# Rotated quarter loop: MLP layers moved inside the next quarter's tiles, look-ups packed into two tiles, index prefetch moved to the scalar engine's queue

A Trainium2 kernel in raw Bass, reviewed for correctness before it was run.

## The reference

~~~python
import numpy as np
import jax
import jax.numpy as jnp
def _softmax(x, axis=-1):
    return jax.nn.softmax(x, axis=axis)
def _gelu(x):
    return jax.nn.gelu(x, approximate=True)
def _silu(x):
    return jax.nn.silu(x)
def _sigmoid(x):
    return jax.nn.sigmoid(x)
def _layernorm(x, axis=-1, eps=1e-05):
    m = jnp.mean(x, axis=axis, keepdims=True)
    v = jnp.var(x, axis=axis, keepdims=True)
    return (x - m) / jnp.sqrt(v + eps)
def _scatter_add(tgt, idx, src, axis=0):
    return tgt.at[idx].add(src)
def _segment_sum(src, seg, n):
    return jax.ops.segment_sum(src, seg, n)
kernel_name = 'mk_dlrm_tower_d1_rec_r8_8ade28'
def setup_inputs(seed: int=0):
    np.random.seed(seed)
    _w = jnp.asarray
    def _rec_inputs():
        import jax
        import jax.numpy as jnp
        _tk = jax.random.key(seed)
        ids = jnp.stack([jax.random.randint(jax.random.fold_in(_tk, 200 + f), (2048,), 0, v, jnp.int32) for f, v in enumerate([1000, 1000, 1250, 12500, 1000, 12500, 125000, 12500, 1000, 1000, 12500, 12500, 1250, 1000, 1250, 1250, 1250, 1000, 1250, 12500, 1250, 1000, 1250, 1000, 12500, 1250])], axis=1)
        tbl_0 = 0.05 * jax.random.normal(jax.random.fold_in(_tk, 500 + 0), (1000, 128), jnp.float32)
        tbl_1 = 0.05 * jax.random.normal(jax.random.fold_in(_tk, 500 + 1), (1000, 128), jnp.float32)
        tbl_2 = 0.05 * jax.random.normal(jax.random.fold_in(_tk, 500 + 2), (1250, 128), jnp.float32)
        tbl_3 = 0.05 * jax.random.normal(jax.random.fold_in(_tk, 500 + 3), (12500, 128), jnp.float32)
        tbl_4 = 0.05 * jax.random.normal(jax.random.fold_in(_tk, 500 + 4), (1000, 128), jnp.float32)
        tbl_5 = 0.05 * jax.random.normal(jax.random.fold_in(_tk, 500 + 5), (12500, 128), jnp.float32)
        tbl_6 = 0.05 * jax.random.normal(jax.random.fold_in(_tk, 500 + 6), (125000, 128), jnp.float32)
        tbl_7 = 0.05 * jax.random.normal(jax.random.fold_in(_tk, 500 + 7), (12500, 128), jnp.float32)
        tbl_8 = 0.05 * jax.random.normal(jax.random.fold_in(_tk, 500 + 8), (1000, 128), jnp.float32)
        tbl_9 = 0.05 * jax.random.normal(jax.random.fold_in(_tk, 500 + 9), (1000, 128), jnp.float32)
        tbl_10 = 0.05 * jax.random.normal(jax.random.fold_in(_tk, 500 + 10), (12500, 128), jnp.float32)
        tbl_11 = 0.05 * jax.random.normal(jax.random.fold_in(_tk, 500 + 11), (12500, 128), jnp.float32)
        tbl_12 = 0.05 * jax.random.normal(jax.random.fold_in(_tk, 500 + 12), (1250, 128), jnp.float32)
        tbl_13 = 0.05 * jax.random.normal(jax.random.fold_in(_tk, 500 + 13), (1000, 128), jnp.float32)
        tbl_14 = 0.05 * jax.random.normal(jax.random.fold_in(_tk, 500 + 14), (1250, 128), jnp.float32)
        tbl_15 = 0.05 * jax.random.normal(jax.random.fold_in(_tk, 500 + 15), (1250, 128), jnp.float32)
        tbl_16 = 0.05 * jax.random.normal(jax.random.fold_in(_tk, 500 + 16), (1250, 128), jnp.float32)
        tbl_17 = 0.05 * jax.random.normal(jax.random.fold_in(_tk, 500 + 17), (1000, 128), jnp.float32)
        tbl_18 = 0.05 * jax.random.normal(jax.random.fold_in(_tk, 500 + 18), (1250, 128), jnp.float32)
        tbl_19 = 0.05 * jax.random.normal(jax.random.fold_in(_tk, 500 + 19), (12500, 128), jnp.float32)
        tbl_20 = 0.05 * jax.random.normal(jax.random.fold_in(_tk, 500 + 20), (1250, 128), jnp.float32)
        tbl_21 = 0.05 * jax.random.normal(jax.random.fold_in(_tk, 500 + 21), (1000, 128), jnp.float32)
        tbl_22 = 0.05 * jax.random.normal(jax.random.fold_in(_tk, 500 + 22), (1250, 128), jnp.float32)
        tbl_23 = 0.05 * jax.random.normal(jax.random.fold_in(_tk, 500 + 23), (1000, 128), jnp.float32)
        tbl_24 = 0.05 * jax.random.normal(jax.random.fold_in(_tk, 500 + 24), (12500, 128), jnp.float32)
        tbl_25 = 0.05 * jax.random.normal(jax.random.fold_in(_tk, 500 + 25), (1250, 128), jnp.float32)
        _rk = jax.random.fold_in(_tk, 7)
        r_dense_x = -0.000514642 + 1.00011 * jax.random.normal(jax.random.fold_in(_rk, 101), (2048, 128), jnp.float32)
        W_top1 = 0.0456912 * jax.random.normal(jax.random.fold_in(_tk, 801), (479, 512), jnp.float32)
        W_top2 = 0.0441942 * jax.random.normal(jax.random.fold_in(_tk, 802), (512, 256), jnp.float32)
        W_top3 = 0.0625 * jax.random.normal(jax.random.fold_in(_tk, 803), (256, 1), jnp.float32)
        b_top1 = jnp.zeros((512,), jnp.float32)
        b_top2 = jnp.zeros((256,), jnp.float32)
        return (r_dense_x, ids, tbl_0, tbl_1, tbl_2, tbl_3, tbl_4, tbl_5, tbl_6, tbl_7, tbl_8, tbl_9, tbl_10, tbl_11, tbl_12, tbl_13, tbl_14, tbl_15, tbl_16, tbl_17, tbl_18, tbl_19, tbl_20, tbl_21, tbl_22, tbl_23, tbl_24, tbl_25, W_top1, b_top1, W_top2, b_top2, W_top3)
    r_dense_x, ids, tbl_0, tbl_1, tbl_2, tbl_3, tbl_4, tbl_5, tbl_6, tbl_7, tbl_8, tbl_9, tbl_10, tbl_11, tbl_12, tbl_13, tbl_14, tbl_15, tbl_16, tbl_17, tbl_18, tbl_19, tbl_20, tbl_21, tbl_22, tbl_23, tbl_24, tbl_25, W_top1, b_top1, W_top2, b_top2, W_top3 = _rec_inputs()
    def _L0_rec_setup():
        import jax, jax.numpy as jnp
        import numpy as np
        F = 26
        D = 128
        B = 2048
        _TRIU_I, _TRIU_J = np.triu_indices(F + 1, k=1)
        _TRIU_I = jnp.asarray(_TRIU_I)
        _TRIU_J = jnp.asarray(_TRIU_J)
        key = jax.random.key(seed)
        k1, k2 = jax.random.split(key)
        sparse_x = jax.random.normal(k1, (B, F, D), dtype=jnp.float32)
        dense_x = jax.random.normal(k2, (B, D), dtype=jnp.float32)
        return {'sparse_x': sparse_x, 'dense_x': dense_x}
    _L0_rec_all = _L0_rec_setup()
    _L0_rec_in = {k: v for k, v in _L0_rec_all.items() if k in ()}
    del _L0_rec_all
    return {'r_dense_x': r_dense_x, 'ids': ids, 'tbl_0': tbl_0, 'tbl_1': tbl_1, 'tbl_2': tbl_2, 'tbl_3': tbl_3, 'tbl_4': tbl_4, 'tbl_5': tbl_5, 'tbl_6': tbl_6, 'tbl_7': tbl_7, 'tbl_8': tbl_8, 'tbl_9': tbl_9, 'tbl_10': tbl_10, 'tbl_11': tbl_11, 'tbl_12': tbl_12, 'tbl_13': tbl_13, 'tbl_14': tbl_14, 'tbl_15': tbl_15, 'tbl_16': tbl_16, 'tbl_17': tbl_17, 'tbl_18': tbl_18, 'tbl_19': tbl_19, 'tbl_20': tbl_20, 'tbl_21': tbl_21, 'tbl_22': tbl_22, 'tbl_23': tbl_23, 'tbl_24': tbl_24, 'tbl_25': tbl_25, 'W_top1': W_top1, 'b_top1': b_top1, 'W_top2': W_top2, 'b_top2': b_top2, 'W_top3': W_top3}
def reference(r_dense_x, ids, tbl_0, tbl_1, tbl_2, tbl_3, tbl_4, tbl_5, tbl_6, tbl_7, tbl_8, tbl_9, tbl_10, tbl_11, tbl_12, tbl_13, tbl_14, tbl_15, tbl_16, tbl_17, tbl_18, tbl_19, tbl_20, tbl_21, tbl_22, tbl_23, tbl_24, tbl_25, W_top1, b_top1, W_top2, b_top2, W_top3):
    import jax
    import jax.numpy as jnp
    def _L0_rec_ref(sparse_x, dense_x):
        import jax, jax.numpy as jnp
        import numpy as np
        F = 26
        D = 128
        B = 2048
        _TRIU_I, _TRIU_J = np.triu_indices(F + 1, k=1)
        _TRIU_I = jnp.asarray(_TRIU_I)
        _TRIU_J = jnp.asarray(_TRIU_J)
        combined = jnp.concatenate([sparse_x, dense_x[:, None, :]], axis=1)
        interact = jnp.einsum('bfd,bgd->bfg', combined, combined)
        return interact[:, _TRIU_I, _TRIU_J]
    e = jnp.stack([tbl_0[ids[:, 0]], tbl_1[ids[:, 1]], tbl_2[ids[:, 2]], tbl_3[ids[:, 3]], tbl_4[ids[:, 4]], tbl_5[ids[:, 5]], tbl_6[ids[:, 6]], tbl_7[ids[:, 7]], tbl_8[ids[:, 8]], tbl_9[ids[:, 9]], tbl_10[ids[:, 10]], tbl_11[ids[:, 11]], tbl_12[ids[:, 12]], tbl_13[ids[:, 13]], tbl_14[ids[:, 14]], tbl_15[ids[:, 15]], tbl_16[ids[:, 16]], tbl_17[ids[:, 17]], tbl_18[ids[:, 18]], tbl_19[ids[:, 19]], tbl_20[ids[:, 20]], tbl_21[ids[:, 21]], tbl_22[ids[:, 22]], tbl_23[ids[:, 23]], tbl_24[ids[:, 24]], tbl_25[ids[:, 25]]], axis=1)
    z = _L0_rec_ref(e, r_dense_x)
    z = z.reshape(z.shape[0], -1)
    h = jnp.concatenate([z, r_dense_x], axis=1)
    h = jnp.maximum(h @ W_top1 + b_top1, 0.0)
    h = jnp.maximum(h @ W_top2 + b_top2, 0.0)
    y = h @ W_top3
    return y
_drawn_inputs = setup_inputs
def setup_inputs(seed=0):
    import zlib
    import numpy as np
    out = dict(_drawn_inputs(seed))
    spreads = {'b_top1': (0.0, 0.1), 'b_top2': (0.0, 0.1)}
    factors = {}
    for name, (base, spread) in spreads.items():
        noise = np.random.default_rng([zlib.crc32(name.encode()), seed]).standard_normal(out[name].shape)
        drawn = base * np.exp(spread * noise) if base else spread * noise
        out[name] = jnp.asarray(drawn.astype(out[name].dtype))
    for name, factor in factors.items():
        out[name] = (out[name] * factor).astype(out[name].dtype)
    return out
~~~

## The kernel before

This version passed the check below.

~~~python
from contextlib import ExitStack
import numpy as np
import concourse.bass as bass
from concourse import mybir
F32 = mybir.dt.float32
F32R = mybir.dt.float32r
F16 = mybir.dt.float16
I32 = mybir.dt.int32
ALU = mybir.AluOpType
ACT = mybir.ActivationFunctionType
P = 128
BATCH = 2048
DIM = 128
TABLES = 26
NF = TABLES + 1
QUARTERS = 4
TILES = 4
QCOLS = TILES * P
HID1, HID2 = 512, 256
ONE_HOT = [0, 1, 4, 8, 9, 13]
ONE_HOT_ROWS = 1000
GATHERED = [f for f in range(TABLES) if f not in ONE_HOT]
FEATURES = ONE_HOT + GATHERED + [TABLES]
NO = len(ONE_HOT)
NG = len(GATHERED)
CHUNKS = 8
CROWS = ONE_HOT_ROWS // CHUNKS
OH_BUFS = 3 if NO % 3 == 0 else 4
DVE_AHEAD = OH_BUFS - 1
RAW_BUFS = 3
SBLK = 4
GROUPS = P // SBLK
T_UNITS = [(a, min(8, NG - a)) for a in range(0, NG, 8)]
G_UNITS = 4
G_PER_UNIT = GROUPS // G_UNITS
UNITS = len(T_UNITS) + G_UNITS
HALF_G = 2 * GROUPS
NK = (NF - 1) // 2
ZCOLS = NF + NK
IROWS = 9
PCHUNK = IROWS * NK
PCHUNKS = NF // IROWS
HALF = QCOLS // 2
MLP_USES = HID1 // P + HID2 // P + 1
LEAD = 4
DVE_UNIT = 1
def chunks_in(t):
    return list(range(NO * CHUNKS * (t - 1) // (TILES - 1), NO * CHUNKS * t // (TILES - 1)))
def chunks_due(n, products):
    return LEAD + products * (n - LEAD) // GROUPS
def reads(tile, u):
    act = [v for v in range(u + 1) if v != DVE_UNIT]
    dve = [v for v in range(u + 1) if v == DVE_UNIT or v >= len(T_UNITS)]
    return (UNITS - 1) * tile + len(act), (G_UNITS + 1) * tile + len(dve)
FPAD = 32
def pair_rows():
    rows = []
    for i in range(NF):
        for k in range(1, NK + 1):
            a, b = sorted((FEATURES[i], FEATURES[(i + k) % NF]))
            rows.append(a * (NF - 1) - a * (a - 1) // 2 + b - a - 1)
    return np.array(rows + list(range(len(rows), len(rows) + DIM)))
def dlrm(nc, dense_cols, ids, ids_rows, tables, w1, b1, w2, b2, w3, out):
    with ExitStack() as ctx:
        def sb(name, shape, dt=F32):
            return ctx.enter_context(nc.sbuf_tensor(name, shape, dt))
        def ps(name, shape):
            return ctx.enter_context(nc.psum_tensor(name, shape, F32))
        def sem(name):
            return ctx.enter_context(nc.semaphore(name))
        tab_hi = sb("tab_hi", [P, NO, CHUNKS, DIM], F32R)
        tab_lo = sb("tab_lo", [P, NO, CHUNKS, DIM], F32R)
        looked_up = sb("looked_up", [P, 2, NO, QCOLS])
        rows = sb("rows", [P, TILES, NG, DIM])
        ct = sb("ct", [P, 2, GROUPS, SBLK, FPAD])
        z = sb("z", [P, 2, NF, HALF_G])
        pairs = sb("pairs", [PCHUNK, PCHUNKS, QCOLS])
        dense_t = sb("dense_t", [P, BATCH])
        h1 = sb("h1", [P, HID1 // P, HALF])
        h2 = sb("h2", [P, HID2 // P, HALF])
        w1_sb = sb("w1_sb", [P, PCHUNKS + 1, HID1])
        w2_sb = sb("w2_sb", [P, HID1 // P, HID2])
        w3_sb = sb("w3_sb", [P, HID2 // P])
        b1_sb = sb("b1_sb", [P, HID1 // P])
        b2_sb = sb("b2_sb", [P, HID2 // P])
        one_hot = sb("one_hot", [CROWS, OH_BUFS, QCOLS], F32R)
        small = sb("small", [33, BATCH // 2])
        ids16 = small[0:NO, :].bitcast(F16)
        y = small[32:33, 0:HALF]
        zero = sb("zero", [P, 1])
        pick = sb("pick", [NO, NO, CROWS], F16)
        row_no_i = sb("row_no_i", [P, CHUNKS], I32)
        row_no = sb("row_no", [P, CHUNKS])
        ident = sb("ident", [P, P])
        idx = sb("idx", [P, TILES, TABLES], I32)
        raw = z[:].rearrange("p h f g -> p (h f g)")[:, 0:RAW_BUFS * CHUNKS * DIM].rearrange(
            "p (r n) -> p r n", r=RAW_BUFS)
        ids_int = ct[0:NO, 0].rearrange("p g s f -> p (g s f)")[:, 0:BATCH].bitcast(I32)
        ring = [ps(f"ring{r}", [P, 2, 512]) for r in range(2)]
        spread_ids = ps("spread_ids", [P, 512])
        table_out = ps("table_out", [P, 512])
        mlp = [ps(f"mlp{r}", [P, 512]) for r in range(2)]
        z_dram = nc.dram_tensor("z_dram", [2, SBLK, 32, ZCOLS, HALF_G], F32, kind="Internal").ap()
        idx_loaded = [sem(f"idx_loaded{t}") for t in range(TILES)]
        dense_loaded = sem("dense_loaded")
        gathered = [sem(f"gathered{t}") for t in range(TILES)]
        ids_loaded = sem("ids_loaded")
        ids_converted = sem("ids_converted")
        raw_loaded = [sem(f"raw_loaded{r}") for r in range(RAW_BUFS)]
        hi_made = sem("hi_made")
        lo_made = sem("lo_made")
        cleared = sem("cleared")
        consts_made = sem("consts_made")
        row_no_made = sem("row_no_made")
        zero_made = sem("zero_made")
        padding_made = sem("padding_made")
        weights_loaded = sem("weights_loaded")
        ids_spread = sem("ids_spread")
        one_hot_made = sem("one_hot_made")
        one_hot_used = sem("one_hot_used")
        table_read = sem("table_read")
        placed = sem("placed")
        ring_filled = sem("ring_filled")
        ring_read_act = sem("ring_read_act")
        ring_read_dve = sem("ring_read_dve")
        z_stored = [sem(f"z_stored{h}") for h in range(2)]
        pairs_loaded = [sem(f"pairs_loaded{h}") for h in range(2)]
        mlp_filled = sem("mlp_filled")
        mlp_read = sem("mlp_read")
        y_stored = sem("y_stored")
        settled = sem("settled")
        block = ctx.enter_context(nc.Block())
        def settle(eng):
            eng.sem_inc(settled, 1)
        def rows_read(q, t):
            return UNITS * (q * TILES + t) + len(T_UNITS)
        def table_rows(f):
            return tables[f].rearrange("(p c) d -> p (c d)", c=CHUNKS)
        def issued_before(n, chunks):
            return min(p for p in range(GROUPS + 1) if chunks_due(len(chunks), p) > n)
        def transposed_unit(t, u):
            first, n = T_UNITS[u]
            dst = ct[:, t % 2].rearrange("p g s f -> p f s g")[:, NO + first:NO + first + n]
            src = ring[(UNITS * t + u) % 2][:].rearrange("p b n -> p (b n)")[:, 0:n * P]
            return dst, src.rearrange("p (k s g) -> p k s g", k=n, s=SBLK)
        def gram_view(r, s):
            return ring[r][32 * s:32 * s + NF, :, 0:4 * SBLK * NF].rearrange(
                "p b (g s f) -> p b g s f", g=4, s=SBLK)[:, :, :, s, :]
        def z_view(t, gu, s):
            at = (t % 2) * GROUPS + gu * G_PER_UNIT
            return z[32 * s:32 * s + NF, t // 2, :, at:at + G_PER_UNIT].rearrange(
                "p f (b g) -> p b g f", b=2)
        @block.sync
        def _(sp):
            def load_idx(q, t):
                sp.dma_start(idx[:, t, :], ids[bass.ds((q * TILES + t) * P, P), :]).then_inc(idx_loaded[t], 16)
            def load_next(q, t):
                sp.wait_ge(gathered[t], 16 * NG * (q + 1))
                settle(sp)
                load_idx(q + 1, t)
            def regroup(q, t):
                h = t // 2
                by_act, by_dve = reads(q * TILES + t, UNITS - 1)
                sp.wait_ge(ring_read_act, by_act)
                settle(sp)
                sp.wait_ge(ring_read_dve, by_dve)
                settle(sp)
                sp.wait_ge(mlp_filled, MLP_USES * (2 * q + h) + 1)
                settle(sp)
                dst = z_dram[h].rearrange("s i j g -> (s i) j g")
                sp.dma_start(dst[:, 0:NF, :], z[:, h, :, :]).then_inc(z_stored[h], 16)
                sp.dma_start(dst[:, NF:ZCOLS, :], z[:, h, 0:NK, :]).then_inc(z_stored[h], 16)
                sp.wait_ge(z_stored[h], 32 * (q + 2))
                settle(sp)
                for c in range(PCHUNKS):
                    for s in range(SBLK):
                        src = bass.AP(z_dram.tensor, z_dram[h, s, c * IROWS, c * IROWS + 1, 0:1].offset,
                                      [[(ZCOLS + 1) * HALF_G, IROWS], [HALF_G, NK], [1, HALF_G]])
                        at = (h * SBLK + s) * HALF_G
                        sp.dma_start(pairs[:, c, at:at + HALF_G], src).then_inc(pairs_loaded[h], 16)
            def store_y(q, h):
                sp.wait_ge(mlp_read, MLP_USES * (2 * q + h + 1) + 1)
                settle(sp)
                dst = out[bass.ds(q * QCOLS + h * HALF, HALF), :].rearrange("(t s g) o -> o s t g", t=2, s=SBLK)
                sp.dma_start(dst, y.rearrange("o (s t g) -> o s t g", s=SBLK, t=2)).then_inc(y_stored, 16)
            sp.sem_inc(y_stored, 16)
            for h in range(2):
                sp.sem_inc(z_stored[h], 32)
            load_idx(0, 0)
            sp.dma_start(ids_int, ids_rows).then_inc(ids_loaded, 16)
            for t in range(1, TILES):
                load_idx(0, t)
            for k, f in enumerate(ONE_HOT):
                if k == RAW_BUFS:
                    sp.dma_start(dense_t[:], dense_cols).then_inc(dense_loaded, 16)
                if k >= RAW_BUFS:
                    sp.wait_ge(lo_made, k - RAW_BUFS + 1)
                sp.dma_start(raw[0:CROWS, k % RAW_BUFS, :], table_rows(f)).then_inc(raw_loaded[k % RAW_BUFS], 16)
            for dst, src in (
                (w1_sb[0:PCHUNK, 0:PCHUNKS, :], w1[0:PCHUNK * PCHUNKS, :].rearrange("(c p) n -> p c n", p=PCHUNK)),
                (w1_sb[:, PCHUNKS, :], w1[PCHUNK * PCHUNKS:PCHUNK * PCHUNKS + DIM, :]),
                (w2_sb[:], w2.rearrange("(c p) n -> p c n", p=P)),
                (w3_sb[:], w3),
                (b1_sb[:], b1),
                (b2_sb[:], b2),
            ):
                sp.dma_start(dst, src).then_inc(weights_loaded, 16)
            with sp.Fori(0, QUARTERS - 1) as q:
                for t in range(TILES):
                    load_next(q, t)
                    if t % 2:
                        regroup(q, t)
                    if t == 2:
                        store_y(q, 0)
                store_y(q, 1)
            regroup(QUARTERS - 1, 1)
            store_y(QUARTERS - 1, 0)
            regroup(QUARTERS - 1, TILES - 1)
            store_y(QUARTERS - 1, 1)
            sp.wait_ge(y_stored, 16 * (2 * QUARTERS + 1))
        @block.gpsimd
        def _(pool):
            pool.memset(ident[:], 0.0).then_inc(cleared, 1)
            pool.memset(pick[:], 0.0).then_inc(cleared, 1)
            pool.iota(row_no_i[:], [[1, CHUNKS]], base=0, channel_multiplier=CHUNKS).then_inc(consts_made, 1)
            pool.wait_ge(cleared, 2)
            pool.affine_select(out=ident[:], in_=ident[:], compare_op=ALU.not_equal, fill=1.0, base=0,
                               pattern=[[-1, P]], channel_multiplier=1).then_inc(consts_made, 1)
            pool.affine_select(out=pick[:], in_=pick[:], compare_op=ALU.not_equal, fill=1.0, base=0,
                               pattern=[[-1, NO], [0, CROWS]], channel_multiplier=1).then_inc(consts_made, 1)
            def gather(t):
                for s, f in enumerate(GATHERED):
                    pool.indirect_dma_start(
                        rows[:, t, s, :], None, tables[f],
                        bass.IndirectOffsetOnAxis(ap=idx[:, t, f:f + 1], axis=0)).then_inc(gathered[t], 16)
            for t in range(TILES):
                pool.wait_ge(idx_loaded[t], 16)
                gather(t)
            with pool.Fori(1, QUARTERS) as q:
                for t in range(TILES):
                    pool.wait_ge(ring_filled, rows_read(q - 1, t))
                    pool.wait_ge(idx_loaded[t], 16 * (q + 1))
                    settle(pool)
                    gather(t)
        @block.tensor
        def _(pe):
            def spread(q, k):
                pe.wait_ge(one_hot_made, CHUNKS * (q * NO + k))
                settle(pe)
                pe.matmul(spread_ids[0:CROWS, :], pick[:, k, :], ids16[:, bass.ds(q * QCOLS, QCOLS)],
                          start=True, stop=True).then_inc(ids_spread, 1)
            def look_up(q, k, c):
                if c == CHUNKS - 2 and k + 1 < NO:
                    spread(q, k + 1)
                pe.wait_ge(one_hot_made, CHUNKS * (q * NO + k) + c + 1)
                if c == 0:
                    pe.wait_ge(table_read, q * NO + k)
                hot = one_hot[:, (k * CHUNKS + c) % OH_BUFS, :]
                pe.matmul(table_out[:], tab_hi[0:CROWS, k, c, :], hot, start=(c == 0), stop=False)
                pe.matmul(table_out[:], tab_lo[0:CROWS, k, c, :], hot, start=False,
                          stop=(c == CHUNKS - 1)).then_inc(one_hot_used, 1)
            def ring_free(q, t, u):
                if isinstance(q, int) and q * TILES + t == 0 and u < 2:
                    return
                by_act, by_dve = reads(q * TILES + t, u - 2) if u >= 2 else reads(q * TILES + t - 1, UNITS + u - 2)
                v = (u - 2) % UNITS
                if v != DVE_UNIT:
                    pe.wait_ge(ring_read_act, by_act)
                if v == DVE_UNIT or v >= len(T_UNITS):
                    pe.wait_ge(ring_read_dve, by_dve)
            def tile(q, t, chunks):
                if chunks and chunks[0] == 0:
                    spread(q + 1, 0)
                pe.wait_ge(gathered[t], 16 * NG * (q + 1))
                for u, (first, n) in enumerate(T_UNITS):
                    r = (UNITS * t + u) % 2
                    ring_free(q, t, u)
                    for i in range(n):
                        mm = pe.transpose(ring[r][:, i // 4, (i % 4) * P:(i % 4 + 1) * P],
                                          rows[:, t, first + i, :], ident[:])
                    mm.then_inc(ring_filled, 1)
                done = 0
                def look_ups(due):
                    nonlocal done
                    while chunks and done < due:
                        look_up(q + 1, *divmod(chunks[done], CHUNKS))
                        done += 1
                look_ups(chunks_due(len(chunks), 0))
                for gu in range(G_UNITS):
                    u = len(T_UNITS) + gu
                    r = (UNITS * t + u) % 2
                    if gu == 0:
                        pe.wait_ge(placed, q * TILES + t + 1)
                        by_act, by_dve = reads(q * TILES + t, len(T_UNITS) - 1)
                        pe.wait_ge(ring_read_act, by_act)
                        pe.wait_ge(ring_read_dve, by_dve)
                    ring_free(q, t, u)
                    for i in range(G_PER_UNIT):
                        g = gu * G_PER_UNIT + i
                        left = ct[:, t % 2, g].rearrange("p s f -> p (s f)")
                        right = ct[:, t % 2, g, :, 0:NF]
                        n = SBLK * NF
                        mm = pe.matmul(ring[r][:, i // 4, (i % 4) * n:(i % 4 + 1) * n], left, right,
                                       start=True, stop=True)
                        if i == G_PER_UNIT - 1:
                            mm.then_inc(ring_filled, 1)
                        look_ups(chunks_due(len(chunks), g + 1))
            def mlp_layers(q, h):
                used = MLP_USES * (2 * q + h)
                n1, n2 = HID1 // P, HID2 // P
                def bank(j):
                    pe.wait_ge(mlp_read, used + j if h + j else MLP_USES * 2 * q + 1)
                    return mlp[(h * MLP_USES + j) % 2]
                pe.wait_ge(pairs_loaded[h], 16 * PCHUNKS * SBLK * (q + 1))
                here = slice(h * HALF, (h + 1) * HALF)
                dense_half = dense_t[:, bass.ds(q * QCOLS + h * HALF, HALF)].rearrange(
                    "p (t s g) -> p s t g", t=2, s=SBLK)
                for m in range(n1):
                    acc = bank(m)
                    cols = slice(m * P, (m + 1) * P)
                    for c in range(PCHUNKS):
                        pe.matmul(acc[:, 0:HALF], w1_sb[0:PCHUNK, c, cols], pairs[:, c, here],
                                  start=(c == 0), stop=False)
                    pe.matmul(acc[:, 0:HALF], w1_sb[:, PCHUNKS, cols], dense_half,
                              start=False, stop=True).then_inc(mlp_filled, 1)
                for m in range(n2):
                    acc = bank(n1 + m)
                    for c in range(n1):
                        if m == 0:
                            pe.wait_ge(mlp_read, used + c + 2)
                        mm = pe.matmul(acc[:, 0:HALF], w2_sb[:, c, m * P:(m + 1) * P], h1[:, c, :],
                                       start=(c == 0), stop=(c == n1 - 1))
                    mm.then_inc(mlp_filled, 1)
                acc = bank(n1 + n2)
                for c in range(n2):
                    pe.wait_ge(mlp_read, used + n1 + c + 2)
                    mm = pe.matmul(acc[0:1, 0:HALF], w3_sb[:, c:c + 1], h2[:, c, :],
                                   start=(c == 0), stop=(c == n2 - 1))
                mm.then_inc(mlp_filled, 1)
            pe.sem_inc(mlp_filled, 1)
            pe.wait_ge(consts_made, 3)
            pe.wait_ge(ids_converted, 1)
            spread(0, 0)
            for k in range(NO):
                pe.wait_ge(lo_made, k + 1)
                for c in range(CHUNKS):
                    look_up(0, k, c)
            pe.wait_ge(padding_made, 2)
            tile(0, 0, [])
            pe.wait_ge(weights_loaded, 16 * 6)
            with pe.Fori(0, QUARTERS - 1) as q:
                for t in range(1, TILES):
                    tile(q, t, chunks_in(t))
                    if t == 2:
                        mlp_layers(q, 0)
                tile(q + 1, 0, [])
                mlp_layers(q, 1)
            for t in range(1, TILES):
                tile(QUARTERS - 1, t, [])
                if t >= 2:
                    mlp_layers(QUARTERS - 1, t - 2)
        @block.scalar
        def _(act):
            def read_table(q, k):
                act.wait_ge(one_hot_used, CHUNKS * (q * NO + k + 1))
                settle(act)
                act.copy(looked_up[:, q % 2, k, :], table_out[:]).then_inc(table_read, 1)
            def tile(q, t, chunks):
                slot = ct[:, t % 2].rearrange("p g s f -> p f s g")
                last = [(k, chunks.index(k * CHUNKS + CHUNKS - 1)) for k in range(NO)
                        if k * CHUNKS + CHUNKS - 1 in chunks]
                act.wait_ge(table_read, NO * (q + 1))
                if not (isinstance(q, int) and q * TILES + t == 0):
                    act.wait_ge(ring_filled, rows_read(q, t - 1))
                settle(act)
                for k in range(NO):
                    act.copy(slot[:, k], looked_up[:, q % 2, k, t * P:(t + 1) * P].rearrange(
                        "p (s g) -> p s g", s=SBLK))
                act.copy(slot[:, NF - 1], dense_t[:, bass.ds((q * TILES + t) * P, P)].rearrange(
                    "p (s g) -> p s g", s=SBLK)).then_inc(placed, 1)
                for u in range(len(T_UNITS)):
                    if u != DVE_UNIT:
                        act.wait_ge(ring_filled, UNITS * (q * TILES + t) + u + 1)
                        act.copy(*transposed_unit(t, u)).then_inc(ring_read_act, 1)
                for gu in range(G_UNITS):
                    u = len(T_UNITS) + gu
                    for k, n in last:
                        if issued_before(n, chunks) // G_PER_UNIT == gu:
                            read_table(q + 1, k)
                    act.wait_ge(ring_filled, UNITS * (q * TILES + t) + u + 1)
                    if gu == 0 and t % 2 == 0:
                        act.wait_ge(z_stored[t // 2], 32 * (q + 1))
                    act.copy(z_view(t, gu, 0), gram_view((UNITS * t + u) % 2, 0))
                    act.copy(z_view(t, gu, 1), gram_view((UNITS * t + u) % 2, 1)).then_inc(ring_read_act, 1)
                for k, n in last:
                    if issued_before(n, chunks) == GROUPS:
                        read_table(q + 1, k)
            def mlp_layers(q, h):
                used = MLP_USES * (2 * q + h)
                n1, n2 = HID1 // P, HID2 // P
                for j in range(n1 + n2):
                    act.wait_ge(mlp_filled, used + j + 2)
                    dst, bias = (h1[:, j, :], b1_sb[:, j:j + 1]) if j < n1 else (h2[:, j - n1, :],
                                                                                 b2_sb[:, j - n1:j - n1 + 1])
                    act.activation(dst, mlp[(h * MLP_USES + j) % 2][:, 0:HALF], ACT.Relu, bias=bias).then_inc(
                        mlp_read, 1)
                act.wait_ge(mlp_filled, used + MLP_USES + 1)
                act.wait_ge(y_stored, 16 * (2 * q + h + 1))
                act.copy(y, mlp[(h * MLP_USES + n1 + n2) % 2][0:1, 0:HALF]).then_inc(mlp_read, 1)
            act.sem_inc(mlp_read, 1)
            act.wait_ge(ids_loaded, 16)
            act.copy(ids16, ids_int).then_inc(ids_converted, 1)
            for k in range(NO):
                act.wait_ge(raw_loaded[k % RAW_BUFS], 16 * (k // RAW_BUFS + 1))
                act.copy(tab_hi[0:CROWS, k].rearrange("p c d -> p (c d)"), raw[0:CROWS, k % RAW_BUFS, :]).then_inc(
                    hi_made, 1)
                if k >= 1:
                    read_table(0, k - 1)
            act.wait_ge(lo_made, NO)
            act.wait_ge(zero_made, 1)
            act.copy(z[:].rearrange("p h f g -> p (h f g)"), zero[:].broadcast_to([P, 2 * NF * HALF_G])).then_inc(
                padding_made, 1)
            read_table(0, NO - 1)
            act.wait_ge(padding_made, 2)
            act.wait_ge(dense_loaded, 16)
            tile(0, 0, [])
            act.wait_ge(weights_loaded, 16 * 6)
            with act.Fori(0, QUARTERS - 1) as q:
                for t in range(1, TILES):
                    tile(q, t, chunks_in(t))
                    if t == 2:
                        mlp_layers(q, 0)
                tile(q + 1, 0, [])
                mlp_layers(q, 1)
            for t in range(1, TILES):
                tile(QUARTERS - 1, t, [])
                if t >= 2:
                    mlp_layers(QUARTERS - 1, t - 2)
        @block.vector
        def _(dve):
            def compare(q, k, c):
                if c == 0:
                    dve.wait_ge(ids_spread, q * NO + k + 1)
                if not (isinstance(q, int) and q * NO + k == 0 and c < OH_BUFS):
                    dve.wait_ge(one_hot_used, CHUNKS * (q * NO + k) + c - OH_BUFS + 1)
                dve.tensor_scalar(one_hot[:, (k * CHUNKS + c) % OH_BUFS, :], spread_ids[0:CROWS, :], row_no[0:CROWS, c:c + 1],
                                  None, ALU.is_equal).then_inc(one_hot_made, 1)
            def read_unit(q, t, gu):
                u = len(T_UNITS) + gu
                dve.wait_ge(ring_filled, UNITS * (q * TILES + t) + u + 1)
                if gu == 0 and t % 2 == 0:
                    dve.wait_ge(z_stored[t // 2], 32 * (q + 1))
                dve.tensor_copy(z_view(t, gu, 2), gram_view((UNITS * t + u) % 2, 2))
                dve.tensor_copy(z_view(t, gu, 3), gram_view((UNITS * t + u) % 2, 3)).then_inc(ring_read_dve, 1)
            def read_transposed(q, t):
                dve.wait_ge(ring_filled, UNITS * (q * TILES + t) + DVE_UNIT + 1)
                dve.tensor_copy(*transposed_unit(t, DVE_UNIT)).then_inc(ring_read_dve, 1)
            def tile(q, t, chunks):
                after = [chunks_due(len(chunks), (gu + 1) * G_PER_UNIT - 1) + 2 for gu in range(G_UNITS)]
                for n, chunk in enumerate(chunks):
                    compare(q + 1, *divmod(chunk, CHUNKS))
                    if n == DVE_AHEAD:
                        read_transposed(q, t)
                    if n in after:
                        read_unit(q, t, after.index(n))
                if not chunks:
                    read_transposed(q, t)
                for gu in range(G_UNITS):
                    if not chunks or after[gu] >= len(chunks):
                        read_unit(q, t, gu)
            dve.wait_ge(consts_made, 3)
            dve.tensor_copy(row_no[:], row_no_i[:]).then_inc(row_no_made, 1)
            dve.memset(zero[:], 0.0).then_inc(zero_made, 1)
            dve.wait_ge(row_no_made, 1)
            for k in range(NO):
                dve.wait_ge(hi_made, k + 1)
                dve.tensor_tensor(tab_lo[0:CROWS, k].rearrange("p c d -> p (c d)"), raw[0:CROWS, k % RAW_BUFS, :],
                                  tab_hi[0:CROWS, k].rearrange("p c d -> p (c d)").bitcast(F32),
                                  ALU.subtract).then_inc(lo_made, 1)
                for c in range(CHUNKS):
                    compare(0, k, c)
                if k == 0:
                    dve.wait_ge(ids_converted, 1)
                    dve.memset(ct[:, :, :, :, NF:FPAD], 0.0).then_inc(padding_made, 1)
            dve.wait_ge(padding_made, 2)
            tile(0, 0, [])
            with dve.Fori(0, QUARTERS - 1) as q:
                for t in range(1, TILES):
                    tile(q, t, chunks_in(t))
                tile(q + 1, 0, [])
            for t in range(1, TILES):
                tile(QUARTERS - 1, t, [])
def kernel(**inputs):
    import concourse.bacc as bacc
    from concourse.bass_utils import run_bass_kernel_spmd
    nc = bacc.Bacc("TRN2", target_bir_lowering=False, num_devices=1)
    ids = np.asarray(inputs["ids"])
    arrays = {name: np.asarray(inputs[name]) for name in
              ["W_top2"] + [f"tbl_{f}" for f in range(TABLES)]}
    arrays["ids"] = ids
    arrays["ids_rows"] = ids.T[ONE_HOT]
    arrays["dense_cols"] = np.asarray(inputs["r_dense_x"]).T
    arrays["W_top1"] = np.asarray(inputs["W_top1"])[pair_rows()]
    for name in ("b_top1", "b_top2", "W_top3"):
        arrays[name] = np.asarray(inputs[name]).reshape(-1, P).T
    feed, aps = {}, {}
    for name, a in arrays.items():
        a = np.ascontiguousarray(a)
        feed[f"in_{name}"] = a
        aps[name] = nc.dram_tensor(f"in_{name}", a.shape, mybir.dt.from_np(a.dtype), kind="ExternalInput").ap()
    out = nc.dram_tensor("out", (BATCH, 1), F32, kind="ExternalOutput").ap()
    dlrm(nc, aps["dense_cols"], aps["ids"], aps["ids_rows"], [aps[f"tbl_{f}"] for f in range(TABLES)],
         aps["W_top1"], aps["b_top1"], aps["W_top2"], aps["b_top2"], aps["W_top3"], out)
    return run_bass_kernel_spmd(nc, [feed], core_ids=[0]).results[0]["out"]
~~~

## The change

The change rotates the quarter loop by two tiles, so that one trip runs tiles 2 and 3 of a quarter and tiles 0 and 1 of the next. In the loop, each half-quarter's MLP runs in a tile of the next quarter, between that tile's transposes and its Gram products, which gives the regrouping through DRAM time to finish. The 48 one-hot look-ups of a quarter are spread over tiles 2 and 3, 24 each. Index rows are prefetched by the scalar engine's DMA queue once the tile's gathers are consumed, and the scalar engine now evacuates transposes before placing the looked-up rows.

~~~diff
--- before.py
+++ after.py
@@ -44,9 +44,9 @@
 MLP_USES = HID1 // P + HID2 // P + 1
 LEAD = 4
 DVE_UNIT = 1
 def chunks_in(t):
-    return list(range(NO * CHUNKS * (t - 1) // (TILES - 1), NO * CHUNKS * t // (TILES - 1)))
+    return list(range(NO * CHUNKS * (t - 2) // 2, NO * CHUNKS * (t - 1) // 2))
 def chunks_due(n, products):
     return LEAD + products * (n - LEAD) // GROUPS
 def reads(tile, u):
     act = [v for v in range(u + 1) if v != DVE_UNIT]
@@ -151,14 +151,8 @@
             return z[32 * s:32 * s + NF, t // 2, :, at:at + G_PER_UNIT].rearrange(
                 "p f (b g) -> p b g f", b=2)
         @block.sync
         def _(sp):
-            def load_idx(q, t):
-                sp.dma_start(idx[:, t, :], ids[bass.ds((q * TILES + t) * P, P), :]).then_inc(idx_loaded[t], 16)
-            def load_next(q, t):
-                sp.wait_ge(gathered[t], 16 * NG * (q + 1))
-                settle(sp)
-                load_idx(q + 1, t)
             def regroup(q, t):
                 h = t // 2
                 by_act, by_dve = reads(q * TILES + t, UNITS - 1)
                 sp.wait_ge(ring_read_act, by_act)
@@ -185,12 +179,12 @@
                 sp.dma_start(dst, y.rearrange("o (s t g) -> o s t g", s=SBLK, t=2)).then_inc(y_stored, 16)
             sp.sem_inc(y_stored, 16)
             for h in range(2):
                 sp.sem_inc(z_stored[h], 32)
-            load_idx(0, 0)
+            sp.dma_start(idx[:, 0, :], ids[0:P, :]).then_inc(idx_loaded[0], 16)
             sp.dma_start(ids_int, ids_rows).then_inc(ids_loaded, 16)
             for t in range(1, TILES):
-                load_idx(0, t)
+                sp.dma_start(idx[:, t, :], ids[t * P:(t + 1) * P, :]).then_inc(idx_loaded[t], 16)
             for k, f in enumerate(ONE_HOT):
                 if k == RAW_BUFS:
                     sp.dma_start(dense_t[:], dense_cols).then_inc(dense_loaded, 16)
                 if k >= RAW_BUFS:
@@ -204,17 +198,14 @@
                 (b1_sb[:], b1),
                 (b2_sb[:], b2),
             ):
                 sp.dma_start(dst, src).then_inc(weights_loaded, 16)
+            regroup(0, 1)
             with sp.Fori(0, QUARTERS - 1) as q:
-                for t in range(TILES):
-                    load_next(q, t)
-                    if t % 2:
-                        regroup(q, t)
-                    if t == 2:
-                        store_y(q, 0)
+                store_y(q, 0)
+                regroup(q, TILES - 1)
                 store_y(q, 1)
-            regroup(QUARTERS - 1, 1)
+                regroup(q + 1, 1)
             store_y(QUARTERS - 1, 0)
             regroup(QUARTERS - 1, TILES - 1)
             store_y(QUARTERS - 1, 1)
             sp.wait_ge(y_stored, 16 * (2 * QUARTERS + 1))
@@ -267,9 +258,9 @@
                 if v != DVE_UNIT:
                     pe.wait_ge(ring_read_act, by_act)
                 if v == DVE_UNIT or v >= len(T_UNITS):
                     pe.wait_ge(ring_read_dve, by_dve)
-            def tile(q, t, chunks):
+            def tile(q, t, chunks=(), between=None):
                 if chunks and chunks[0] == 0:
                     spread(q + 1, 0)
                 pe.wait_ge(gathered[t], 16 * NG * (q + 1))
                 for u, (first, n) in enumerate(T_UNITS):
@@ -285,8 +276,10 @@
                     while chunks and done < due:
                         look_up(q + 1, *divmod(chunks[done], CHUNKS))
                         done += 1
                 look_ups(chunks_due(len(chunks), 0))
+                if between:
+                    between()
                 for gu in range(G_UNITS):
                     u = len(T_UNITS) + gu
                     r = (UNITS * t + u) % 2
                     if gu == 0:
@@ -345,44 +338,46 @@
                 pe.wait_ge(lo_made, k + 1)
                 for c in range(CHUNKS):
                     look_up(0, k, c)
             pe.wait_ge(padding_made, 2)
-            tile(0, 0, [])
+            tile(0, 0)
             pe.wait_ge(weights_loaded, 16 * 6)
+            tile(0, 1)
             with pe.Fori(0, QUARTERS - 1) as q:
-                for t in range(1, TILES):
-                    tile(q, t, chunks_in(t))
-                    if t == 2:
-                        mlp_layers(q, 0)
-                tile(q + 1, 0, [])
-                mlp_layers(q, 1)
-            for t in range(1, TILES):
-                tile(QUARTERS - 1, t, [])
-                if t >= 2:
-                    mlp_layers(QUARTERS - 1, t - 2)
+                tile(q, 2, chunks_in(2))
+                tile(q, 3, chunks_in(3))
+                tile(q + 1, 0, between=lambda: mlp_layers(q, 0))
+                tile(q + 1, 1, between=lambda: mlp_layers(q, 1))
+            tile(QUARTERS - 1, 2)
+            mlp_layers(QUARTERS - 1, 0)
+            tile(QUARTERS - 1, 3)
+            mlp_layers(QUARTERS - 1, 1)
         @block.scalar
         def _(act):
             def read_table(q, k):
                 act.wait_ge(one_hot_used, CHUNKS * (q * NO + k + 1))
                 settle(act)
                 act.copy(looked_up[:, q % 2, k, :], table_out[:]).then_inc(table_read, 1)
-            def tile(q, t, chunks):
+            def tile(q, t, chunks=(), between=None):
                 slot = ct[:, t % 2].rearrange("p g s f -> p f s g")
                 last = [(k, chunks.index(k * CHUNKS + CHUNKS - 1)) for k in range(NO)
                         if k * CHUNKS + CHUNKS - 1 in chunks]
+                for u in range(len(T_UNITS)):
+                    if u != DVE_UNIT:
+                        act.wait_ge(ring_filled, UNITS * (q * TILES + t) + u + 1)
+                        act.copy(*transposed_unit(t, u)).then_inc(ring_read_act, 1)
                 act.wait_ge(table_read, NO * (q + 1))
-                if not (isinstance(q, int) and q * TILES + t == 0):
-                    act.wait_ge(ring_filled, rows_read(q, t - 1))
                 settle(act)
                 for k in range(NO):
                     act.copy(slot[:, k], looked_up[:, q % 2, k, t * P:(t + 1) * P].rearrange(
                         "p (s g) -> p s g", s=SBLK))
                 act.copy(slot[:, NF - 1], dense_t[:, bass.ds((q * TILES + t) * P, P)].rearrange(
                     "p (s g) -> p s g", s=SBLK)).then_inc(placed, 1)
-                for u in range(len(T_UNITS)):
-                    if u != DVE_UNIT:
-                        act.wait_ge(ring_filled, UNITS * (q * TILES + t) + u + 1)
-                        act.copy(*transposed_unit(t, u)).then_inc(ring_read_act, 1)
+                if not isinstance(q, int) or q < QUARTERS - 1:
+                    act.dma_start(idx[:, t, :], ids[bass.ds(((q + 1) % QUARTERS * TILES + t) * P, P), :]).then_inc(
+                        idx_loaded[t], 16)
+                if between:
+                    between()
                 for gu in range(G_UNITS):
                     u = len(T_UNITS) + gu
                     for k, n in last:
                         if issued_before(n, chunks) // G_PER_UNIT == gu:
@@ -422,21 +417,22 @@
                 padding_made, 1)
             read_table(0, NO - 1)
             act.wait_ge(padding_made, 2)
             act.wait_ge(dense_loaded, 16)
-            tile(0, 0, [])
+            tile(0, 0)
             act.wait_ge(weights_loaded, 16 * 6)
+            tile(0, 1)
             with act.Fori(0, QUARTERS - 1) as q:
-                for t in range(1, TILES):
-                    tile(q, t, chunks_in(t))
-                    if t == 2:
-                        mlp_layers(q, 0)
-                tile(q + 1, 0, [])
-                mlp_layers(q, 1)
-            for t in range(1, TILES):
-                tile(QUARTERS - 1, t, [])
-                if t >= 2:
-                    mlp_layers(QUARTERS - 1, t - 2)
+                tile(q, 2, chunks_in(2))
+                tile(q, 3, chunks_in(3))
+                tile(q + 1, 0, between=lambda: mlp_layers(q, 0))
+                tile(q + 1, 1, between=lambda: mlp_layers(q, 1))
+            tile(QUARTERS - 1, 2)
+            mlp_layers(QUARTERS - 1, 0)
+            tile(QUARTERS - 1, 3)
+            mlp_layers(QUARTERS - 1, 1)
+            for t in range(2):
+                act.wait_ge(idx_loaded[t], 16 * (QUARTERS + 1))
         @block.vector
         def _(dve):
             def compare(q, k, c):
                 if c == 0:
@@ -454,9 +450,9 @@
                 dve.tensor_copy(z_view(t, gu, 3), gram_view((UNITS * t + u) % 2, 3)).then_inc(ring_read_dve, 1)
             def read_transposed(q, t):
                 dve.wait_ge(ring_filled, UNITS * (q * TILES + t) + DVE_UNIT + 1)
                 dve.tensor_copy(*transposed_unit(t, DVE_UNIT)).then_inc(ring_read_dve, 1)
-            def tile(q, t, chunks):
+            def tile(q, t, chunks=()):
                 after = [chunks_due(len(chunks), (gu + 1) * G_PER_UNIT - 1) + 2 for gu in range(G_UNITS)]
                 for n, chunk in enumerate(chunks):
                     compare(q + 1, *divmod(chunk, CHUNKS))
                     if n == DVE_AHEAD:
@@ -482,15 +478,17 @@
                 if k == 0:
                     dve.wait_ge(ids_converted, 1)
                     dve.memset(ct[:, :, :, :, NF:FPAD], 0.0).then_inc(padding_made, 1)
             dve.wait_ge(padding_made, 2)
-            tile(0, 0, [])
+            tile(0, 0)
+            tile(0, 1)
             with dve.Fori(0, QUARTERS - 1) as q:
-                for t in range(1, TILES):
-                    tile(q, t, chunks_in(t))
-                tile(q + 1, 0, [])
-            for t in range(1, TILES):
-                tile(QUARTERS - 1, t, [])
+                tile(q, 2, chunks_in(2))
+                tile(q, 3, chunks_in(3))
+                tile(q + 1, 0)
+                tile(q + 1, 1)
+            tile(QUARTERS - 1, 2)
+            tile(QUARTERS - 1, 3)
 def kernel(**inputs):
     import concourse.bacc as bacc
     from concourse.bass_utils import run_bass_kernel_spmd
     nc = bacc.Bacc("TRN2", target_bir_lowering=False, num_devices=1)
~~~

## The check

The check is the build for the chip, then a run in the instruction-level simulator with its race detector on. The run must end, and the outputs must be finite and agree with the reference within bounds. The ways it can end:

A. it passes
B. a data race: two accesses to the same memory (SBUF, PSUM or DRAM) that nothing orders, a PSUM bank conflict among them
C. a semaphore race: a wait that different increments can meet, or an increment or clear that is not ordered with a wait and can change what the wait sees
D. deadlock or hang: instructions wait on each other for ever, whether the build finds the cycle, the simulator stops, or the run times out
E. NaN or inf turns up in an output or on the way
F. wrong values: finite, but they differ from the reference by more than the check allows
G. a read of memory that was never written or still holds another tile's data, or an access out of bounds
H. the build refuses the kernel: no space, an operand or instruction that the hardware rules do not allow, or a check of the builder such as low-precision accumulation
I. the chip stops the program with an error

## The review, before the run

**`idx` (least trusted).** `load_next` waited explicitly on `gathered[t]`. The new `act.dma_start(idx[:, t, :], ...)` has no wait of its own.
- Its order comes through a chain. PE waits `gathered[t] >= 16*20*(q+1)` and transposes. The transposes increment `ring_filled`. ACT waits `UNITS*(q*TILES+t)+u+1` for u=0 and u=2 earlier in its own stream.
- The wait nearest the DMA, on `table_read`, would not be enough: it only proves this quarter's look-ups are finished.
- The order therefore holds if a wait in front of an ACT copy also holds back a later DMA on the same queue. In-order issue gives that. If it did not, this would be a write-after-read race with the gathers.

**`idx_loaded` counts.** For t=0,1: one load from SP, one from the static `tile(0, t)`, three in the loop, so 80. ACT's last wait is `16*(QUARTERS+1)` = 80. For t=2,3: 16+48 = 64, and Pool's last wait is 16*4 = 64. Each load is issued after Pool consumed the previous count, so increments cannot mix. The last prefetch wraps by `% QUARTERS` to rows 0–255: in bounds, never used, and awaited.

**`ct`.** The old wait `rows_read(q, t-1)` is gone. ACT's first write to a slot now follows `ring_filled >= 7*tile+1`. That is after PE's Gram products of tile-2, since PE completes in order. Padding and `ids_int` are still covered by `padding_made >= 2`.

**`ring`.** ACT still increments 2+4=6 per tile and DVE 1+4=5, in the order `reads` assumes. The parity (7t+u)%2 repeats each quarter because 28 is even. ACT and DVE read Gram results from different quadrants.

**Look-ups.** `chunks_in(2)` is 0–23 and `chunks_in(3)` is 24–47. Dues run 4+20p//32, from 4 to 24.
- Last chunks n=7, 15, 23 fall at p=7, 20, 32, so ACT reads the table before Gram units 0 and 2 and at the tile's end.
- n=8 falls at p=8 and n=16 at p=21, each after the needed `table_read` can happen.
- DVE's `after` is [10, 15, 20, 25]. Compare 10 needs look-up 7, issued at p=7, before unit 0 completes at p=8. Compare 15 needs look-up 12, at p=15. Compare 20 needs look-up 17, at p=23. Unit 3 is read after the loop.
- The spread at n=14 (p=18) needs compare 15, available from p=15. At n=22 it needs compare 23, which needs look-up 20. No cycle.
- Chunks 24 and 48 are multiples of 3, so the `one_hot` slots agree.

**MLP and SP order.** SP runs `regroup(0,1)`, then per trip y(q,0), regroup(q,3), y(q,1), regroup(q+1,1).
- regroup(q,3) needs `mlp_filled >= 7(2q+1)+1`, that is mlp(q,0), which PE runs in tile (q+1,0).
- mlp(q,1) in tile (q+1,1) needs regroup(q,3), which does not depend on that tile.
- regroup(q+1,1) needs mlp(q,1), which precedes that tile's Gram products.
- The Gram products of (q+1,0) need `z_stored[0] >= 32*(q+2)`, met by regroup(q,1).
- The `mlp_filled` wait also protects `pairs` and `z_dram` from being overwritten early.
- `y` is protected by `y_stored >= 16*(2q+h+1)`; eight stores plus the seed give 16*9.

**`looked_up`.** ACT writes parity (q+1)%2 in tiles (q,2) and (q,3). That parity was last read in tile (q-1,3). Tile (q+1,0) waits `table_read >= 6(q+2)`, met by the end of tile (q,3).

**Other points.** PE, ACT and DVE visit all 16 tiles in the same order, and both MLP sides appear at the same place. Empty-tuple `chunks` works in `last`, `after` and `look_ups`. `q % 2` was already accepted, so the modulo in the DMA address should build. Arithmetic and memory allocation are unchanged, so no new NaN or rounding path appears.

Chances: A 75%, B 11%, C 3%, D 4%, E 1%, F 2%, G 1%, H 3%, I 0%.

Forecast: A.

## The result

The version passed the check.

## An earlier try

An earlier version of this change failed with a semaphore race:

~~~text
SemaphoreRace: The program ends on core 0 but no engine of the core is ordered after these semaphore increments. Wait for each on core 0 before the program ends (a plain Pool drain also waits for Pool's own DMAs):
  semaphore $100 idx_loaded0: Activation (I-2574) (incremented it to 80)
  semaphore $101 idx_loaded1: Activation (I-2706) (incremented it to 80)
~~~

From that version to this one:

~~~diff
--- before.py
+++ after.py
@@ -430,6 +430,8 @@
             mlp_layers(QUARTERS - 1, 0)
             tile(QUARTERS - 1, 3)
             mlp_layers(QUARTERS - 1, 1)
+            for t in range(2):
+                act.wait_ge(idx_loaded[t], 16 * (QUARTERS + 1))
         @block.vector
         def _(dve):
             def compare(q, k, c):
~~~

## Which parts matter

Each of these was run through the same check:

- the change without its part at lines 48 to 160 (from `return list(range(NO * CHUNKS * (t - 1) // (TILES - 1), NO * CHUNKS * `) of the kernel before: deadlocked ("DeadlockException: Deadlock detected! / simulate(): machine quiescent with 5 timeline(s) still parked — deadlock: /   core 0 I-112: parked on SemWait { wait: SyncWait { sync_type: semaphore, id: 135, ant_name: Some("mlp_read"), wait_mode: sem_ge_reg, wait_value: None, wait_reg: Some("SP_tmp_109") }, receive_overhead_ns: 0 }")
- the change without its part at lines 372 to 384 (from `act.wait_ge(table_read, NO * (q + 1))`) of the kernel before: deadlocked ("DeadlockException: Deadlock detected! / simulate(): machine quiescent with 7 timeline(s) still parked — deadlock: /   core 0 I-112: parked on SemWait { wait: SyncWait { sync_type: semaphore, id: 135, ant_name: Some("mlp_read"), wait_mode: sem_ge_reg, wait_value: None, wait_reg: Some("SP_tmp_109") }, receive_overhead_ns: 0 }")

## Why

**Index prefetch.** The scalar queue's `act.dma_start(idx[:, t, :], ...)` has no wait of its own on `gathered[t]`. Three things order it:
- PE's `pe.wait_ge(gathered[t], 16 * NG * (q + 1))` precedes the tile's transposes.
- Those transposes increment `ring_filled`.
- ACT waits for `UNITS * (q * TILES + t) + u + 1`, with u=0 and u=2, earlier in the same tile.

The `table_read` wait alone would let the load overwrite offsets still being gathered. A prefetch placed before the transposed copies would lose this order (not run).

**The end count.** For t=0 and t=1 there is one SP load, one in the static tile and three in the loop, so 16*5 = 80. Pool's last wait is 16*4 = 64. The earlier try ended with nothing ordered after the fifth load, and the tool named exactly those two semaphores, "incremented it to 80". The added `act.wait_ge(idx_loaded[t], 16 * (QUARTERS + 1))` is the only difference from that try. For t=2 and t=3 the count stops at 64, which Pool waits for. `(q + 1) % QUARTERS` keeps the unused fifth load inside `ids`.

**Look-up schedule.** Only tiles 2 and 3 of a trip carry chunks, so `chunks_in(2)` and `chunks_in(3)` must cover 0–47. With the old body they give 16–31 and 32–47, and that run deadlocked (it also put back SP's `load_idx` and `load_next` definitions, which are then not used). Counting by the code:
- The prologue leaves `ids_spread` at 6 and `one_hot_made` at 48.
- In tile (0,2), DVE's first statement is compare(1,2,0), which waits for `ids_spread` >= 9.
- PE skips its opening spread because `chunks[0]` is 16. It does its transposes, then waits in look_up(1,2,0) for `one_hot_made` >= 65.
- PE's next spread comes after that wait, and DVE's next compare comes after its own. Each holds the other.

SP's printed wait on `mlp_read` follows from this: its first such wait is store_y(0,0), which needs 8 and has the seed 1.

**ACT tile body.** The other left-out run restores the old body. That drops the transposed copies' new place, the prefetch and the `between()` call together, brings back the `rows_read(q, t - 1)` wait, and it deadlocked. By the code, two of the losses each suffice:
- Without the prefetch, `idx_loaded[0]` stays at 16. Pool's trip q=1 stops at 32, and PE's tile (1,0) stops at `gathered[0]` >= 640.
- Without `between()`, nothing in the loop raises `mlp_read`.

The run does not separate these, and it does not test the order of copies against placement.

**Place of `between`.** On both engines it follows the transposes and precedes the Gram units. On PE, `ring_free` for u=2 waits for ACT's copy of u=0 and stands before `between()`. If ACT ran the MLP before its transposed copies, it would wait for `mlp_filled` while PE waited for `ring_read_act` (not run).

**SP order.** regroup(q,3) stands before store_y(q,1). Swapped, the store would wait for mlp(q,1), whose inputs come from the regroup behind it (not run).

**`ct` slots.** The removed `rows_read(q, t-1)` wait is replaced by a later count. ACT's first write to the slot follows `ring_filled` >= 7*tile+1, and DVE's follows 7*tile+2. Both counts come after the Gram products of tile-2 in PE order.

**Not settled.** The pass shows that the orders hold together in the simulator. No run isolates the removed `rows_read` wait, the modulo, or the SP order.

## On a chip

No chip run is shown. The PSUM page of the Trainium skill says that two engines accessing one bank and 32-partition quadrant at the same time raise a collision error; the code keeps ACT and DVE in different quadrants for the Gram reads (`32 * s`, s = 0, 1 against 2, 3), which that page reports as clean. How the chip's timing and its float32r arithmetic compare with the simulator's rests on nothing shown. The prefetch also needs the waits in front of ACT's copies to hold back a DMA that ACT issues later; the Trainium skill's page Advanced Engine Details and Errata lists an engine instruction's semaphore wait after its push into the engine's queue, so nothing shown settles this point for the chip.

## The review in hindsight

The forecast was right. The deciding step was counting `idx_loaded` per slot: "so 80. ACT's last wait is `16*(QUARTERS+1)` = 80". The earlier try failed at that very count, without the wait. The review also traced the prefetch back through `ring_filled` to `gathered[t]` instead of trusting the nearer `table_read` wait, and it worked the look-up schedule through with numbers for both tiles.

Two small flaws remain. It wrote that "The Gram products of (q+1,0) need `z_stored[0] >= 32*(q+2)`", but that wait belongs to the ACT and DVE copies into `z`, not to PE's products. For `ct` it gave only ACT's first write and left out DVE's copy, which waits for 7*tile+2. Neither changes the result.

## What to carry to other kernels

When a prefetch runs once past the last use, count its semaphore to the end of the program. The unused load still needs an engine ordered after it, as the earlier try showed.
When a loop is rotated, check that the work lists of the remaining trips still cover everything. The run with the old `chunks_in` skipped chunks 0–15 and deadlocked.
When a helper gains a callback or a DMA, check that its body really issues it on each engine that another engine waits for. The run with the old ACT body accepted `between` and never called it.
